# A change to a kernel

A Trainium2 kernel in raw Bass. Each change is traced through the code before it is run; then its result is given, and at the end why.

## The inputs

From the reference program:

~~~python
kernel_name = 'mk_seq_postln_d2_jaxref_r8_36e66a'
~~~

The reference program's inputs, by name, type and shape:

~~~text
L0_attn_x: float32 [4, 512, 512]
L0_attn_Wqkv: float32 [512, 384]
L0_attn_bqkv: float32 [384]
L0_attn_Wo: float32 [128, 512]
L0_attn_bo: float32 [512]
L0_ffn_gate_w: float32 [2048, 512]
L0_ffn_gate_scale: float32 [2048, 1]
L0_ffn_up_w: float32 [2048, 512]
L0_ffn_up_scale: float32 [2048, 1]
L0_ffn_down_w: float32 [512, 2048]
L0_ffn_down_scale: float32 [512, 1]
L1_attn_Wqkv: float32 [512, 384]
L1_attn_bqkv: float32 [384]
L1_attn_Wo: float32 [128, 512]
L1_attn_bo: float32 [512]
L1_ffn_w1: float32 [1376, 512]
L1_ffn_w2: float32 [1376, 512]
L1_ffn_w3: float32 [512, 1376]
~~~

## The kernel

This version passes the check below. Parts that the changes do not touch are left out, as marked.

~~~python
from contextlib import ExitStack
import numpy as np
import concourse.bass as bass
from concourse import mybir
F32 = mybir.dt.float32
F16 = mybir.dt.float16
BF16 = mybir.dt.bfloat16
F8 = mybir.dt.float8e4
I32 = mybir.dt.int32
ALU = mybir.AluOpType
ACT = mybir.ActivationFunctionType
AX = mybir.AxisListType
RMAX = bass.bass_isa.ReduceOp.max
P = 128
B, SEQ, H = 4, 512, 512
D = H // 4
KT = H // P
TT = SEQ // P
# ... lines 19 to 21 left out
NT1 = -(-F1 // P)
# ... lines 23 to 25 left out
BLK = 64
STRIPE = NT1 * P
SBLK = STRIPE // BLK
NSTR = 2 * KT * NT1 * P // STRIPE
PAIR = 2 * F1
PBLK = PAIR // BLK
# ... lines 32 to 39 left out
                0.33791524171829224, 0.44070982933044434, 0.5626170039176941,
                0.7229568362236023, 1.0], np.float32)
BOUNDS = (NF4[:-1] + NF4[1:]) * np.float32(0.5)
# ... lines 43 to 52 stand in the diff
        def sb(name, shape, dt=F32):
            return ctx.enter_context(nc.sbuf_tensor(name, shape, dt))
        def sem(name):
            return ctx.enter_context(nc.semaphore(name))
# ... lines 57 to 59 left out
        x_nat = sb("x_nat", [P, B * TT * H])
# ... lines 61 to 66 left out
        wqkv = sb("wqkv", [P, 1536])
# ... lines 68 to 80 left out
        tmp16 = sb("tmp16", [P, 26])
# ... lines 82 to 93 left out
        rp2 = sb("rp2", [P, 24])
        rinvp2 = sb("rinvp2", [P, 24])
        fac = sb("fac", [P, 12])
# ... lines 97 to 102 left out
        xs = view(reg_t, 10240, 2048)
# ... lines 104 to 113 left out
        nraw = view(reg_n, 0, STRIPE)
        nacc = view(reg_n, 1408, STRIPE)
        nrel = [view(reg_n, 2816 + 704 * i, 704, BF16) for i in range(2)]
# ... lines 117 to 122 left out
        wq_h = view(wqkv, 0, 768, F16)
        wq_l = view(wqkv, 768, 768, F16)
        def attn_bufs(reg, at):
            return dict(qT=view(reg, at, 512), kT=view(reg, at + 512, 512), v=view(reg, at + 1024, 512),
                        oT=view(reg, at + 1536, 512),
# ... lines 128 to 133 stand in the diff
        bufs = [attn_bufs(reg_a, 0), attn_bufs(reg_t, 5632)]
        def tq3_bank(i, part):
            return ((y_ps, bank[0:4])[i // 4])[(2 * i + part) % 4]
        bank = [ctx.enter_context(nc.psum_tensor(f"bank{i}", [P, 512], F32)) for i in range(8)]
        bank16 = [t[:, :].bitcast(F16) for t in bank]
        q_ps, k_ps, v_ps, o_ps = bank[0], bank[1], bank[2], bank[3]
        roll = bank[4:8]
        g_ps, u_ps = bank[0:2], bank[2:4]
        y_ps = bank[4:8]
# ... lines 143 to 146 left out
        s_xn = [sem(f"s_xn{i}") for i in range(B)]
        s_raw = [sem("s_raw0"), sem("s_raw1")]
        s_wraw1 = sem("s_wraw1")
        s_w1 = sem("s_w1")
        s_nraw = sem("s_nraw")
        s_out = sem("s_out")
        p_init = sem("p_init")
        p_red = sem("p_red")
        a_sum = sem("a_sum")
        a_neg = sem("a_neg")
# ... lines 157 to 161 left out
        v_rc = sem("v_rc")
        v_diag = sem("v_diag")
        v_sc1 = sem("v_sc1")
        v_init = sem("v_init")
        t_misc = sem("t_misc")
        v_misc = sem("v_misc")
        class AttnSems:
            def __init__(self, tag):
                self.q_mm = sem(tag + "_q_mm")
                self.k_mm = sem(tag + "_k_mm")
                self.v_mm = sem(tag + "_v_mm")
# ... lines 173 to 176 left out
                self.xt_mm = sem(tag + "_xt_mm")
# ... lines 178 to 185 left out
                self.xb = sem(tag + "_xb")
                self.y_rd = sem(tag + "_y_rd")
                self.ln = sem(tag + "_ln")
                self.xhi = sem(tag + "_xhi")
                self.xlo = sem(tag + "_xlo")
        class FfnSems:
            def __init__(self, tag):
# ... lines 193 to 195 left out
                self.xt_mm = sem(tag + "_xt_mm")
# ... lines 197 to 201 left out
                self.y_rd = sem(tag + "_y_rd")
                self.ln = sem(tag + "_ln")
                self.xb = sem(tag + "_xb")
                self.xcp = sem(tag + "_xcp")
                self.xhi = sem(tag + "_xhi")
                self.xlo = sem(tag + "_xlo")
        class QuantSems:
            def __init__(self, tag):
                self.xn = sem(tag + "_xn")
                self.rel = sem(tag + "_rel")
# ... lines 212 to 218 left out
        at = [AttnSems(f"a{l}") for l in range(2)]
        ff = [FfnSems(f"f{l}") for l in range(2)]
# ... lines 221 to 228 stand in the diff
            return sum(stream[i][0] == stream[n][0] for i in range(n + 1))
        w3_part = [(t, half, half * SBLK, SBLK if half == 0 else PBLK - SBLK) for t in range(2) for half in range(2)]
        def chunk_src(kind, m, c):
            if kind == "amax":
                return io["w12n"][4 * m + c], STRIPE
            return io["tern"][m][c], 2048
# ... lines 235 to 242 left out
        def _(sp):
            sp.dma_start(wqkv[:, :].rearrange("p (k f) -> p k f", k=KT), io["wqkv"][0]).then_inc(s_w0, 16)
            sp.dma_start(bcol[:, :, :], io["bcol"]).then_inc(s_const, 16)
            sp.dma_start(bv_bc[:, 0, :], io["bv"][0]).then_inc(s_const, 16)
            sp.dma_start(bv_bc[:, 1, :], io["bv"][1]).then_inc(s_const, 16)
            sp.dma_start(bo_bc[:, :], io["bo"][0]).then_inc(s_const, 16)
            sp.dma_start(wo[:, :], io["wo"][0]).then_inc(s_w0, 16)
            sp.dma_start(g_sc[:, :], io["gsc"]).then_inc(s_const, 16)
            sp.dma_start(u_sc[:, :], io["usc"]).then_inc(s_const, 16)
            sp.dma_start(sc_bc[:, :], io["dsc"]).then_inc(s_const, 16)
# ... lines 253 to 256 left out
            for n, (kind, m, c) in enumerate(stream):
                if n >= 2:
                    sp.wait_ge(chunk_user(n - 2), used_count(n - 2))
# ... lines 260 to 263 left out
                sp.dma_start(dst, src).then_inc(s_raw[n % 2], 16)
                if n in (8, 12, 16):
                    load_x(n // 4 - 1)
                if n == 10:
                    sp.dma_start(wraw1, io["wqkv1"]).then_inc(s_wraw1, 16)
            sp.wait_ge(at[0].y_mm, B * TT)
            sp.dma_start(wo[:, :], io["wo"][1]).then_inc(s_w1, 16)
            sp.wait_ge(at[0].xb, B * TT)
            sp.dma_start(bo_bc[:, :], io["bo"][1]).then_inc(s_w1, 16)
            def load_stripe(s):
                src = io["w12n"][s] if isinstance(s, int) else \
                    io["w12n"][bass.ds(s, 1), :, :].rearrange("a p f -> p (a f)")
                sp.dma_start(nraw, src).then_inc(s_nraw, 16)
            def copy_x(b):
                sp.wait_ge(ff[0].ln, b + 1)
                o = b * (TT * H)
                dst = x_nat[:, o:o + TT * H] if isinstance(b, int) else x_nat[:, bass.ds(o, TT * H)]
                sp.dma_start(dst, xs).then_inc(ff[0].xcp, 16)
            n_last = len(stream) - 1
            sp.wait_ge(v_raw, used_count(n_last))
            load_stripe(0)
            sp.wait_ge(nf.rel, NB)
            load_stripe(1)
            with sp.Fori(1, B) as b:
                sp.wait_ge(nf.rel, b * (2 * NB))
                load_stripe(b * 2)
                copy_x(b - 1)
                sp.wait_ge(nf.rel, b * (2 * NB) + NB)
                load_stripe(b * 2 + 1)
            def load_w3(c, dst, done):
                t, _, b0, nb = w3_part[c]
                sp.dma_start(dst[:, 0:nb * BLK], io["w3n"][t][:, b0 * BLK:(b0 + nb) * BLK]).then_inc(done, 16)
            sp.wait_ge(nf.rel, NSTR * NB)
            load_w3(2, am3[0], s_am3[0])
            sp.wait_ge(nf.dq, NSTR)
            load_w3(1, am3[1], s_am3[1])
            copy_x(B - 1)
            sp.wait_ge(v_am3, 2)
# ... lines 302 to 309 stand in the diff
                             x_nat[:, bass.ds(b * (TT * H), TT * H)].rearrange("p (t f) -> p t f", t=TT)
                             ).then_inc(s_out, 16)
            sp.wait_ge(s_out, 16 * B)
        @block.gpsimd
        def _(pool):
# ... lines 315 to 321 left out
            pool.wait_ge(v_init, 1)
            pool.partition_all_reduce(fac[:, 1:2], fac[:, 0:1], P, RMAX).then_inc(p_red, 1)
            def add_bo(l, b):
                a = at[l]
                for t in range(TT):
                    v = x_nat[:, (b * TT + t) * H:(b * TT + t + 1) * H]
                    pool.tensor_tensor(v, v, bo_bc[:, :], ALU.add).then_inc(a.xb, 1)
# ... lines 329 to 333 left out
            pool.partition_all_reduce(fac[:, 5:6], fac[:, 4:5], P, RMAX).then_inc(p_red, 1)
# ... lines 335 to 339 left out
            def norm_stripe(s):
                pool.wait_ge(s_nraw, 16 * (s + 1))
                v = nraw.rearrange("p (b c) -> p b c", c=BLK)
                r = rc[:, bass.ds(s * SBLK, SBLK)].unsqueeze(2).to_broadcast([P, SBLK, BLK])
                pool.tensor_tensor(v, v, r, ALU.mult).then_inc(nf.xn, 1)
            def add_x(b):
                f = ff[0]
                pool.wait_ge(f.y_rd, 4 * b + 4)
                for t in range(TT):
                    off = (b * TT + t) * H
                    xn = x_nat[:, bass.ds(off, H)] if not isinstance(b, int) else x_nat[:, off:off + H]
# ... lines 351 to 361 stand in the diff
                    if j == 1 and not first:
                        add_x(b - 1)
# ... lines 364 to 367 left out
            pool.wait_ge(v_init, 4)
            pool.partition_all_reduce(fac[:, 9:10], fac[:, 8:9], P, RMAX).then_inc(p_red, 1)
            def norm_w3(c):
                t, half, b0, nb = w3_part[c]
                if c == 0:
# ... lines 373 to 403 stand in the diff
        @block.scalar
        def _(act):
# ... lines 406 to 408 left out
            act.wait_ge(v_init, 2)
# ... lines 410 to 415 left out
            def compare(m, c):
# ... lines 417 to 422 left out
                act.drain()
                act.activation(below[i % 2], below[i % 2], ACT.Exp, scale=-BIG).then_inc(a_neg, 1)
            def q_evac(l, b):
# ... lines 426 to 428 left out
                act.activation(u["qT"], q_ps[:, :], ACT.Identity, bias=bqs[:, l:l + 1], scale=sc).then_inc(a.q_sb, 1)
            def x_hi(a, kt, src, b):
                act.activation(xh[:, kt, bass.ds(b * SEQ, SEQ)] if not isinstance(b, int) else
                               xh[:, kt, b * SEQ:(b + 1) * SEQ], src[:, :], ACT.Copy, scale=XSCALE).then_inc(a.xhi, 1)
            def attention(l):
                a, u = at[l], bufs[l]
                q_evac(l, 0)
                if l == 0:
                    act.wait_ge(a.v_mm, 1)
                    load_xT(1)
                    sum_abs(0)
                for b in range(B):
# ... lines 441 to 453 left out
                    if l == 1 and b == 0:
                        act.wait_ge(ff[0].xcp, 16 * B)
                    for kt in (0, 2):
                        act.wait_ge(a.t_mm, 4 * b + kt + 1)
                        act.activation(u["pT"][:, kt, :], roll[kt][:, :], ACT.Copy).then_inc(a.pt_a, 1)
                    if l == 0 and b + 2 < B:
                        act.wait_ge(a.v_mm, b + 2)
                        load_xT(b + 2)
                    act.wait_ge(a.o_mm, b + 1)
                    act.activation(u["oT"], o_ps[:, :], ACT.Copy).then_inc(a.o_sb, 1)
                    if b >= 1:
# ... lines 465 to 470 stand in the diff
                        for c in range(1, 4):
# ... lines 472 to 477 stand in the diff
            def relus_w3(c, k0, n):
                w = w3_part[c][3] * BLK
                for k in range(k0, k0 + n):
                    if k == 0:
                        act.wait_ge(n3.xn, c + 1)
# ... lines 483 to 489 stand in the diff
                relus_w3(0, k0, SHARE_A[b][i])
            def w3_hi(c):
                t, half, b0, nb = w3_part[c]
                w = nb * BLK
                act.wait_ge(n3.dq, c + 1)
                if half == 0:
                    wait(act, n3.tq_mm, 8 * t)
                act.activation(n3h[:, half * STRIPE:half * STRIPE + w], nacc[:, 0:w], ACT.Copy).then_inc(n3.hi, 1)
            def w3_tq_hi(i):
                t, r, s0, ns = tq3_groups[i]
                act.wait_ge(n3.tq_mm, 2 * i + 1)
                act.activation(w3h[:, s0:s0 + ns, (2 * t + r) * P:(2 * t + r + 1) * P],
                               tq3_bank(i, 0)[:, :].bitcast(F16)[:, 0:ns * P].rearrange(
                                   "p (s f) -> p s f", f=P), ACT.Copy).then_inc(n3.tq_a, 1)
            def ffn0():
# ... lines 505 to 512 left out
                def body(b, first):
                    for j in range(NT0):
                        n = b * NT0 + j
                        half = int(j >= SPLIT)
                        s = 2 * b + half
                        act.wait_ge(f.g_mm, n + 1)
# ... lines 519 to 526 stand in the diff
                            if not (first and half == 0 and k < 2):
                                act.wait_ge(nf.stt, m - 1)
                            act.activation(nrel[(k + half) % 2], nraw, ACT.Relu, scale=BIG,
                                           bias=-BIG * float(BOUNDS[k])).then_inc(nf.rel, 1)
# ... lines 531 to 536 stand in the diff
                            wait(act, f.tq_mm, 4 * sd if not (first and j == SPLIT) else 0)
                            act.activation(nhi, nacc, ACT.Copy).then_inc(nf.hi, 1)
                        if j == 2 and not first:
# ... lines 540 to 542 left out
                        if j == 6 and not first:
                            for kt, pb in enumerate((g_ps[1], u_ps[1], g_ps[0], u_ps[0])):
                                act.wait_ge(f.xt_mm, 4 * (b - 1) + kt + 1)
                                x_hi(f, kt, pb, b - 1)
                body(0, True)
                with act.Fori(1, B) as b:
                    body(b, False)
                act.wait_ge(nf.dq, NSTR)
# ... lines 551 to 559 stand in the diff
                    for j in range(NT1):
                        n = b * NT1 + j
                        act.wait_ge(f.g_mm, n + 1)
                        if not first or j >= 2:
                            act.wait_ge(f.lo, n - 1 if j else n)
                        act.activation(sring[:, j % 2, :], g_ps[j % 2][:, :], ACT.Silu,
# ... lines 566 to 571 stand in the diff
                            for c in (1, 2):
                                relus_w3(c, sum(SHARE_F[c - 1][:j]), SHARE_F[c - 1][j])
                            if j == 5:
                                w3_hi(1)
                            if j in (8, 9):
                                w3_tq_hi(2 * (j - 8))
                                w3_tq_hi(2 * (j - 8) + 1)
                    if first:
                        relus_w3(2, sum(SHARE_F[1]), NB - sum(SHARE_F[1]))
                        w3_hi(2)
                        relus_w3(3, 0, NB)
                        w3_hi(3)
# ... lines 584 to 593 left out
        def _(pe):
# ... lines 595 to 600 left out
            def project_qk(l, b):
# ... lines 602 to 604 left out
                else:
                    pe.wait_ge(ff[0].xlo, 4 * (b + 1))
# ... lines 607 to 617 left out
            def project_v(l, b):
# ... lines 619 to 629 left out
                m.then_inc(a.v_mm, 1)
            def transpose_x(src, done, banks, kts):
                for kt in kts:
                    for t in range(TT):
                        m = pe.transpose(banks[kt][:, t * P:(t + 1) * P], src[:, t * H + kt * P:t * H + (kt + 1) * P],
                                         idf[:, :])
                    m.then_inc(done, 1)
            def attention(l):
                a, u = at[l], bufs[l]
                project_qk(l, 0)
                project_v(l, 0)
                for b in range(B):
# ... lines 642 to 648 stand in the diff
                                  stop=True).then_inc(a.s_mm, 1)
                    if b + 1 < B:
# ... lines 651 to 678 left out
                                      start=(kt == 0), stop=(kt == KT - 1))
                    m.then_inc(a.o_mm, 1)
# ... lines 681 to 694 stand in the diff
                    pe.wait_ge(f.lo, n + 1)
                    pe.ldweights(hring[:, j % 4, 0:P], tile_position=(0, 0))
                    pe.wait_ge(v_tern, 12)
                    for part, ring in enumerate((hring, lring)):
                        for t in range(TT):
                            m = pe.matmul(y_ps[t][:, :], ring[:, j % 4, t * P:(t + 1) * P], td[:, j, :],
# ... lines 701 to 713 left out
                def body(b, first):
                    c0 = b * SEQ
                    for j in range(NT0):
                        n = b * NT0 + j
                        if j == 0:
                            pe.wait_ge(at[0].xlo, 4 * (b + 1))
                            pe.wait_ge(v_tern, 8)
                        for ps, w, mm, used, tqs, k in ((g_ps[j % 2], tg, f.g_mm, f.silu, nf.tq_a, 0),
# ... lines 722 to 728 left out
                            if j in (7, 8) and not first:
                                pe.wait_ge(f.xlo, 4 * (b - 1) + 2 * (j - 7) + k + 1)
                            i = 0
                            for kt in range(KT):
                                for x in (xh, xl):
                                    xv = x[:, kt, bass.ds(c0, SEQ)] if not first else x[:, kt, 0:SEQ]
                                    m = pe.matmul(ps[:, :], w[:, kt, j * P:(j + 1) * P], xv,
# ... lines 736 to 741 stand in the diff
                                    pe.wait_ge(at[0].xlo, 4 * B)
                                else:
                                    pe.wait_ge(f.y_rd, 4 * b)
# ... lines 745 to 749 left out
                        if j == 6 and not first:
                            pe.wait_ge(f.ln, b)
                            for kt, (pb, used, d) in enumerate(((g_ps[1], f.silu, 0), (u_ps[1], f.h, 0),
                                                                (g_ps[0], f.silu, 1), (u_ps[0], f.h, 1))):
                                pe.wait_ge(used, n + d)
                                transpose_x(xs, f.xt_mm, {kt: pb}, [kt])
                body(0, True)
                with pe.Fori(1, B) as b:
                    body(b, False)
# ... lines 759 to 766 stand in the diff
                    c0 = b * SEQ
                    for j in range(NT1):
                        n = b * NT1 + j
                        if j == 0:
                            pe.wait_ge(at[1].xlo, 4 * (b + 1))
                        for ps, s0, mm, used in ((g_ps[j % 2], 0, f.g_mm, f.silu),
                                                 (u_ps[j % 2], KT * NT1, f.u_mm, f.h)):
# ... lines 774 to 776 left out
                            for kt in range(KT):
                                for w, x in ((w12h, xh), (w12h, xl), (w12l, xh)):
                                    xv = x[:, kt, bass.ds(c0, SEQ)] if not first else x[:, kt, 0:SEQ]
                                    m = pe.matmul(ps[:, :], w[:, s0 + KT * j + kt, :], xv,
# ... lines 781 to 786 stand in the diff
                        if first and j == 8:
                            transpose_w3((2, 3))
                    if first:
                        for half in range(2):
                            if half:
                                pe.wait_ge(f.silu, NT1)
                                pe.wait_ge(f.h, NT1)
                                transpose_w3(range(4, 8))
                            for used in (n3.tq_a, n3.tq_d):
                                pe.wait_ge(used, 4 * (half + 1))
                            down(b, half * 2 * P, 2 * P, half)
                    else:
                        pe.wait_ge(f.y_rd, 4 * b)
                        down(b, 0, H, 1)
                def down(b, c0, w, last):
                    for j in range(NT1):
                        rows = P if j < NT1 - 1 else LASTROWS
                        pe.wait_ge(f.lo, b * NT1 + j + 1)
# ... lines 805 to 811 left out
                def transpose_w3(groups):
                    for i in groups:
                        t, r, s0, ns = tq3_groups[i]
                        if i % 4 == 0:
                            pe.wait_ge(n3.lo, 2 * t + 2)
                        for part, (src, used) in enumerate(((n3h, n3.tq_a), (n3l, n3.tq_d))):
# ... lines 818 to 822 left out
                            m.then_inc(n3.tq_mm, 1)
# ... lines 824 to 830 left out
            pe.wait_ge(nf.tq_a, 2 * NSTR)
            pe.wait_ge(nf.tq_d, 2 * NSTR)
# ... lines 833 to 836 left out
        def _(dve):
            TS, TTo, STT = dve.tensor_scalar, dve.tensor_tensor, dve.scalar_tensor_tensor
            def pow2_of(out, src):
                TS(out, src, TINY, None, ALU.max)
                dve.drain()
                o = out.bitcast(I32)
                TS(o, o, 0x7F800000, None, ALU.bitwise_and)
                dve.drain()
            def inverse_pow2(out, p2, bits):
                m = TS(out.bitcast(I32), p2.bitcast(I32), -1.0, float((254 + bits) << 23), ALU.mult, ALU.add)
                dve.drain()
                return m
            def tern(m, c):
                n = stream.index(("tern", m, c))
                chunk_wait(dve, n)
                i = 4 * m + c
                dve.wait_ge(a_neg, i + 1)
                STT(out=tern_dst(m, c), in0=raw2[n % 2], scalar=thr[:, m, 0:1], in1=below[i % 2], op0=ALU.is_ge,
                    op1=ALU.subtract, **tern_mode(m)).then_inc(v_tern, 1)
            def absmax(m, c):
                n = stream.index(("amax", m, c))
                chunk_wait(dve, n)
                k0 = (4 * m + c) * SBLK
                dve.tensor_reduce(am[:, k0:k0 + SBLK], raw2[n % 2][:, 0:STRIPE].rearrange("p (b c) -> p b c", c=BLK),
                                  AX.X, ALU.max, apply_absolute_value=True).then_inc(v_raw, 1)
# ... lines 862 to 871 left out
            def ln_stats(src):
                for t in range(TT):
                    dve.bn_stats(stats[:, t, :], src(t))
                dve.drain()
                for t in range(TT):
                    dve.bn_aggr(mv[:, t, :], stats[:, t, :])
                dve.drain()
            def ln_rsqrt():
                var, y, z = nv[:, 0, :], nv[:, 1, :], nv[:, 2, :]
                TS(var, mv[:, :, 1], EPS, None, ALU.add)
                dve.drain()
                TS(y.bitcast(I32), var.bitcast(I32), 1, None, ALU.logical_shift_right)
                dve.drain()
                TS(y.bitcast(I32), y.bitcast(I32), -1.0, float(0x5F3759DF), ALU.mult, ALU.add)
                dve.drain()
                for _ in range(3):
                    STT(out=z, in0=y, scalar=-0.5, in1=y, op0=ALU.mult, op1=ALU.mult)
                    dve.drain()
                    TTo(z, z, var, ALU.mult)
                    dve.drain()
                    STT(out=y, in0=z, scalar=1.5, in1=y, op0=ALU.add, op1=ALU.mult)
                    dve.drain()
# ... lines 894 to 897 left out
            def layernorm(src, dst, done):
                ln_stats(src)
                ln_rsqrt()
                ln_apply(src, dst, done)
            def x_lo(a, kt, src, b):
                c = slice(b * SEQ, (b + 1) * SEQ) if isinstance(b, int) else bass.ds(b * SEQ, SEQ)
                STT(out=xl[:, kt, c], in0=src[:, :], scalar=XSCALE, in1=xh[:, kt, c], op0=ALU.mult,
                    op1=ALU.subtract).then_inc(a.xlo, 1)
            def attention(l):
                a, u = at[l], bufs[l]
                def k_evac(b):
# ... lines 909 to 911 left out
                    else:
                        TS(u["kT"], k_ps[:, :], fac[:, 6:7], bcol[:, 1, 1:2], ALU.mult, ALU.add).then_inc(a.k_sb, 1)
                def v_evac(b):
                    dve.wait_ge(a.v_mm, b + 1)
# ... lines 916 to 919 left out
                    if l == 0:
                        TTo(out, src, bias, ALU.add).then_inc(a.v_sb, 1)
# ... lines 922 to 924 left out
                def tile(b):
                    return lambda t: x_nat[:, (b * TT + t) * H:(b * TT + t + 1) * H]
                k_evac(0)
                v_evac(0)
                for b in range(B):
                    for t in range(TT):
                        dve.wait_ge(a.s_mm, 4 * b + t + 1)
                        dve.tensor_reduce(nmax[:, t:t + 1], roll[t][:, :], AX.X, ALU.max, negate=True).then_inc(a.mx, 1)
                    if l == 0 and b == 1:
# ... lines 934 to 939 stand in the diff
                        thresholds()
                    if l == 0 and b >= 1:
                        tern(b - 1, 0)
# ... lines 943 to 948 left out
                    if l == 1 and b == 0:
                        dve.wait_ge(ff[0].xcp, 16 * B)
                        w3_diag()
                    for kt in (1, 3):
                        dve.wait_ge(a.t_mm, 4 * b + kt + 1)
                        dve.tensor_copy(u["pT"][:, kt, :], roll[kt][:, :]).then_inc(a.pt_d, 1)
# ... lines 955 to 957 left out
                        v_evac(b + 1)
                    if b >= 1:
# ... lines 960 to 965 stand in the diff
                        dve.wait_ge(s_wraw1, 16)
                        dve.tensor_reduce(fac[:, 4:5], wraw1, AX.X, ALU.max,
# ... lines 968 to 970 left out
                    dve.drain()
                    for t in range(TT):
                        dve.wait_ge(a.y_mm, 4 * b + t + 1)
# ... lines 974 to 987 stand in the diff
            def stt(ph, k, w, slot, m):
                dve.wait_ge(ph.rel, m + 1)
                if k == 0:
                    TS(nacc[:, 0:w], nrel[slot][:, 0:w], float(STEPS[0]), float(NF4[0]), ALU.min,
                       ALU.add).then_inc(ph.stt, 1)
                else:
                    STT(out=nacc[:, 0:w], in0=nrel[slot][:, 0:w], scalar=float(STEPS[k]), in1=nacc[:, 0:w],
                        op0=ALU.min, op1=ALU.add).then_inc(ph.stt, 1)
                dve.drain()
            def dequant(ph, scales, nb):
                v = nacc[:, 0:nb * BLK].rearrange("p (b c) -> p b c", c=BLK)
                TTo(v, v, scales.unsqueeze(2).to_broadcast([P, nb, BLK]), ALU.mult).then_inc(ph.dq, 1)
            def ffn0():
                f = ff[0]
                def nf_lo(s):
                    dve.wait_ge(nf.hi, s + 1)
                    TTo(nlo, nacc, nhi, ALU.subtract).then_inc(nf.lo, 1)
                    dve.drain()
# ... lines 1006 to 1012 left out
                def tile_of(t):
                    return xs[:, t * H:(t + 1) * H]
                def scale_y(b):
                    dve.wait_ge(f.d_mm, NT0 * (b + 1))
                    for t in range(TT):
                        TTo(tile_of(t), y_ps[t][:, :], sc_bc[:, :], ALU.mult).then_inc(f.y_rd, 1)
                def body(b, first):
                    for j in range(NT0):
                        n = b * NT0 + j
                        half = int(j >= SPLIT)
# ... lines 1023 to 1025 left out
                        STT(out=sring[:, j % 2, :], in0=u_ps[j % 2][:, :], scalar=u_sc[:, j:j + 1],
                            in1=sring[:, j % 2, :], op0=ALU.mult, op1=ALU.mult).then_inc(f.h, 1)
                        if j == SPLIT or (j == 0 and not first):
                            nf_lo(s - 1)
                        if not first:
                            if j == 1:
                                scale_y(b - 1)
                            if j == 3:
                                dve.wait_ge(f.xb, b)
                                ln_stats(tile_of)
                            if j == 4:
# ... lines 1037 to 1046 stand in the diff
                            dve.wait_ge(f.xt_mm, 4 * b)
                        if j in (SPLIT - 1, NT0 - 1):
                            cols = am[:, bass.ds(s * SBLK, SBLK)]
# ... lines 1050 to 1054 left out
                        if j == 6 and not first:
                            for kt, pb in enumerate((g_ps[1], u_ps[1], g_ps[0], u_ps[0])):
                                dve.wait_ge(f.xhi, 4 * (b - 1) + kt + 1)
                                x_lo(f, kt, pb, b - 1)
                body(0, True)
                with dve.Fori(1, B) as b:
# ... lines 1061 to 1072 stand in the diff
                    stt(n3, k, w, (c * NB + k) % 2, c * NB + k)
            def steps_a(b, i):
                k0 = sum(sum(p) for p in SHARE_A[:b]) + sum(SHARE_A[b][:i])
                steps_w3(0, k0, SHARE_A[b][i])
            def w3_dequant(c):
                t, _, b0, nb = w3_part[c]
                k0 = 8 * SBLK + t * PBLK + b0
                dequant(n3, am[:, k0:k0 + nb], nb)
            def w3_lo(c):
                _, half, _, nb = w3_part[c]
                w, cs = nb * BLK, half * STRIPE
                dve.wait_ge(n3.hi, c + 1)
                TTo(n3l[:, cs:cs + w], nacc[:, 0:w], n3h[:, cs:cs + w], ALU.subtract).then_inc(n3.lo, 1)
                dve.drain()
            def w3_tq_lo(i):
                t, r, s0, ns = tq3_groups[i]
                dve.wait_ge(n3.tq_mm, 2 * i + 2)
                dve.tensor_copy(w3l[:, s0:s0 + ns, (2 * t + r) * P:(2 * t + r + 1) * P],
                                tq3_bank(i, 1)[:, :].bitcast(F16)[:, 0:ns * P].rearrange(
                                    "p (s f) -> p s f", f=P)).then_inc(n3.tq_d, 1)
            def ffn1():
# ... lines 1094 to 1096 left out
                def residual(b):
                    dve.wait_ge(f.d_mm, NT1 * (b + 1))
# ... lines 1099 to 1102 left out
                    for t in range(TT):
                        tmp = ytmp[:, t * H:(t + 1) * H]
                        TTo(tmp, y_ps[t][:, :], sc_bc[:, :], ALU.mult).then_inc(f.y_rd, 1)
                    dve.drain()
# ... lines 1107 to 1109 left out
                    dve.drain()
                    layernorm(xv, xv, f.ln)
                    dve.drain()
                def body(b, first):
                    for j in range(NT1):
                        n = b * NT1 + j
                        dve.wait_ge(f.u_mm, n + 1)
# ... lines 1117 to 1122 stand in the diff
                            if j == 0:
                                w3_lo(0)
                            for c in (1, 2):
                                steps_w3(c, sum(SHARE_F[c - 1][:j]), SHARE_F[c - 1][j])
                            if j == 4:
                                w3_dequant(1)
                            if j == 5:
                                w3_lo(1)
                            if j in (8, 9):
                                w3_tq_lo(2 * (j - 8))
                                w3_tq_lo(2 * (j - 8) + 1)
                    if first:
                        steps_w3(2, sum(SHARE_F[1]), NB - sum(SHARE_F[1]))
                        w3_dequant(2)
                        w3_lo(2)
                        steps_w3(3, 0, NB)
                        w3_dequant(3)
                        w3_lo(3)
# ... lines 1141 to 1146 left out
            def split_wqkv1():
# ... lines 1148 to 1150 left out
                dve.wait_ge(at[0].v_mm, B)
                TS(wraw1, wraw1, fac[:, 7:8], None, ALU.mult)
                dve.drain()
                dve.tensor_copy(wq_h, wraw1)
                dve.drain()
                TTo(wq_l, wraw1, wq_h, ALU.subtract)
                TS(fac[:, 6:7], fac[:, 6:7], 2.0 ** -(WBITS + XS_BITS), None, ALU.mult)
                dve.drain()
                TS(fac[:, 7:8], fac[:, 6:7], SCALE, None, ALU.mult)
            def block_scales(c0, nr, nb, r0):
                v, n = am[:, c0:c0 + nr * nb], nr * nb
                TS(rc[:, c0:c0 + n], v, 1e-38, None, ALU.max)
                v = v.rearrange("p (r b) -> p r b", b=nb)
                dve.tensor_reduce(tmp16[:, r0:r0 + nr], v, AX.X, ALU.max)
                dve.drain()
                dve.reciprocal(rc[:, c0:c0 + n], rc[:, c0:c0 + n])
                pow2_of(rp2[:, r0:r0 + nr], tmp16[:, r0:r0 + nr])
# ... lines 1168 to 1173 stand in the diff
                    dve.wait_ge(s_am3[slot], 16 * (1 if c in (1, 2) else 2))
                    k0 = 8 * SBLK + t * PBLK + b0
                    dve.tensor_reduce(am[:, k0:k0 + nb], am3[slot][:, 0:nb * BLK].rearrange("p (b c) -> p b c", c=BLK),
                                      AX.X, ALU.max, apply_absolute_value=True).then_inc(v_am3, 1)
                dve.drain()
                block_scales(8 * SBLK, 2, PBLK, 2 * NT1)
                dve.wait_ge(p_red, 3)
                TS(fac[:, 10:11], fac[:, 9:10], TINY, None, ALU.max)
                dve.drain()
# ... lines 1183 to 1186 left out
                dve.drain()
# ... lines 1188 to 1201 left out
            dve.drain()
            dve.tensor_reduce(fac[:, 0:1], tmp16[:, 0:NT0], AX.X, ALU.max, apply_absolute_value=True
                              ).then_inc(v_init, 1)
            TS(bqs[:, 0:2], bcol[:, :, 0], SCALE, None, ALU.mult).then_inc(v_init, 1)
            dve.wait_ge(p_red, 1)
            pow2_of(fac[:, 2:3], fac[:, 1:2])
            inverse_pow2(fac[:, 3:4], fac[:, 2:3], -4)
            TS(g_sc[:, :], g_sc[:, :], 1.0 / XSCALE, None, ALU.mult)
            TS(u_sc[:, :], u_sc[:, :], 1.0 / XSCALE, fac[:, 3:4], ALU.mult, ALU.mult)
# ... lines 1211 to 1223 stand in the diff
            dve.drain()
            attention(1)
# ... lines 1226 to 1278 left out
~~~

## The check

Each version is built for the chip and then run in the instruction-level simulator with its race detector on. The run must end, and the outputs must be finite and agree with the reference within bounds. A version can fail by a data race, a semaphore race, a deadlock, NaN or inf, wrong values, a read of memory that it has not written, or a refusal by the build. The simulator fills memory that was never written with NaN and refuses most reads of bytes that still belong to an earlier tile.

## Change 1, to the kernel above

~~~diff
--- before.py
+++ after.py
@@ -43,10 +43,11 @@
 STEPS = NF4[1:] - NF4[:-1]
 NB = len(BOUNDS)
 BIG = 2.0 ** 60
+SHARE_0 = [0, 0, 0, 1, 2, 3, 3, 3, 3]
 SHARE = [[0, 1, 2, 1, 2, 2, 1, 3, 3, 0, 0, 0, 0, 0, 0, 0], [0, 0, 0, 0, 0, 0, 0, 0, 0, 0, 2, 2, 3, 3, 3, 2]]
 SPLIT = 9
 SHARE_A = [(0, 2), (2, 3), (2, 3), (0, 3)]
-SHARE_F = [[3, 3, 3, 3, 3, 0, 0, 0, 0, 0, 0], [0, 0, 0, 0, 0, 0, 3, 3, 2, 2, 3]]
+SHARE_F = [[3, 3, 3, 3, 3, 0, 0, 0, 0, 0, 0], [0, 0, 0, 0, 0, 2, 3, 3, 2, 2, 3]]
 def build(nc, io):
     ctx = ExitStack()
     with ctx:
@@ -128,6 +129,7 @@
                         pr=view(reg, at + 2048, 2048).rearrange("p (t k) -> p t k", t=TT),
                         pT=view(reg, at + 4096, 2048).rearrange("p (t q) -> p t q", t=TT))
         diag3 = view(reg_t, 11776, 2 * P)
+        nraw3 = [nraw, wqkv[:, 0:STRIPE]]
         am3 = [nraw, view(reg_n, 2816, STRIPE)]
         ytmp = view(reg_n, 0, TT * H)
         tq3_groups = [(t, r, s0, ns) for t in range(2) for r in range(2) for s0, ns in ((0, 8), (8, NT1 - 8))]
@@ -221,8 +223,9 @@
         nf = QuantSems("nf")
         n3 = QuantSems("n3")
         stream = ([("sum", m, c) for m in range(3) for c in range(4)]
-                  + [("tern", m, c) for m in range(3) for c in range(4)]
-                  + [("amax", m, c) for m in range(2) for c in range(4)])
+                  + [("tern", 0, c) for c in range(4)] + [("amax", 0, c) for c in range(2)]
+                  + [("tern", 1, c) for c in range(4)] + [("amax", 0, 2), ("amax", 0, 3), ("amax", 1, 0)]
+                  + [("tern", 2, c) for c in range(4)] + [("amax", 1, c) for c in range(1, 4)])
         def chunk_user(n):
             return {"sum": a_sum, "tern": v_tern, "amax": v_raw}[stream[n][0]]
         def used_count(n):
@@ -302,8 +305,11 @@
             load_w3(3, am3[1], s_am3[1])
             load_w3(0, am3[0], s_am3[0])
             for c in range(1, len(w3_part)):
-                sp.wait_ge(n3.rel, c * NB)
-                load_w3(c, nraw, s_nraw)
+                if c == 1:
+                    sp.wait_ge(at[1].v_mm, B)
+                else:
+                    sp.wait_ge(n3.rel, (c - 1) * NB)
+                load_w3(c, nraw3[c % 2], s_nraw)
             with sp.Fori(0, B) as b:
                 sp.wait_ge(ff[1].ln, b + 1)
                 sp.dma_start(io["out"][bass.ds(b, 1), :, :, :].rearrange("a p t f -> p (a t) f"),
@@ -351,11 +357,12 @@
                     tile = xs[:, t * H:(t + 1) * H]
                     m = pool.tensor_tensor(tile, tile, xn, ALU.add)
                 m.then_inc(f.xb, 1)
-            pool.wait_ge(v_rc, 1)
             def body(b, first):
                 for j in range(NT0):
                     lo0(b * NT0 + j, j)
-                    if j == 0:
+                    if j == (2 if first else 0):
+                        if first:
+                            pool.wait_ge(v_rc, 1)
                         norm_stripe(2 * b)
                     if j == SPLIT:
                         norm_stripe(2 * b + 1)
@@ -373,31 +380,31 @@
                     pool.wait_ge(v_rc, 2)
                 else:
                     pool.wait_ge(s_nraw, 16 * (NSTR + c))
-                v = nraw[:, 0:nb * BLK].rearrange("p (b c) -> p b c", c=BLK)
+                v = nraw3[c % 2][:, 0:nb * BLK].rearrange("p (b c) -> p b c", c=BLK)
                 k0 = 8 * SBLK + t * PBLK + b0
                 r = rc[:, k0:k0 + nb].unsqueeze(2).to_broadcast([P, nb, BLK])
                 pool.tensor_tensor(v, v, r, ALU.mult).then_inc(n3.xn, 1)
             pool.wait_ge(s_w1, 32)
-            pool.wait_ge(ff[0].xcp, 16 * B)
             for b in range(B):
+                pool.wait_ge(ff[0].xcp, 16 * (b + 1))
                 pool.wait_ge(ff[0].xlo, 4 * (b + 1))
                 add_bo(1, b)
                 if b == 0:
                     norm_w3(0)
+                if b == B - 1:
+                    norm_w3(1)
             def body1(b, first):
                 f = ff[1]
-                if first:
-                    norm_w3(1)
                 for j in range(NT1):
                     n = b * NT1 + j
                     pool.wait_ge(f.hi, n + 1)
                     pool.tensor_tensor(hl1[:, j, :], sring[:, j % 2, :],
                                        hh1[:, j, :], ALU.subtract).then_inc(f.lo, 1)
                     if first:
-                        if j == 5:
+                        if j == 0:
                             norm_w3(2)
-                if first:
-                    norm_w3(3)
+                        if j == 6:
+                            norm_w3(3)
             body1(0, True)
             with pool.Fori(1, B) as b:
                 body1(b, False)
@@ -465,6 +472,8 @@
                         for kt in range(KT):
                             act.wait_ge(a.xt_mm, 4 * (b - 1) + kt + 1)
                             x_hi(a, kt, roll[kt], b - 1)
+                    elif l == 1:
+                        last_x_hi(ff[0])
                     if l == 0 and b == 0:
                         sum_abs(2)
                     if l == 0 and b >= 1:
@@ -472,6 +481,7 @@
                             compare(b - 1, c)
                     if l == 1:
                         relu_a(b, 1)
+            def last_x_hi(a):
                 for kt in range(KT):
                     act.wait_ge(a.xt_mm, 4 * (B - 1) + kt + 1)
                     x_hi(a, kt, roll[kt], B - 1)
@@ -483,7 +493,7 @@
                     m = c * NB + k
                     if m >= 2:
                         act.wait_ge(n3.stt, m - 1)
-                    act.activation(nrel[m % 2][:, 0:w], nraw[:, 0:w], ACT.Relu, scale=BIG,
+                    act.activation(nrel[m % 2][:, 0:w], nraw3[c % 2][:, 0:w], ACT.Relu, scale=BIG,
                                    bias=-BIG * float(BOUNDS[k])).then_inc(n3.rel, 1)
             def relu_a(b, i):
                 k0 = sum(sum(p) for p in SHARE_A[:b]) + sum(SHARE_A[b][:i])
@@ -519,8 +529,9 @@
                         wait(act, f.lo, n - 1 if not first or j >= 2 else 0)
                         act.activation(sring[:, j % 2, :], g_ps[j % 2][:, :], ACT.Silu,
                                        scale=g_sc[:, j:j + 1]).then_inc(f.silu, 1)
-                        k0 = sum(SHARE[half][:j])
-                        for k in range(k0, k0 + SHARE[half][j]):
+                        share = SHARE_0 if first and half == 0 else SHARE[half]
+                        k0 = sum(share[:j])
+                        for k in range(k0, k0 + share[j]):
                             if k == 0:
                                 act.wait_ge(nf.xn, s + 1)
                             m = s * NB + k
@@ -531,6 +542,8 @@
                         act.wait_ge(f.h, n + 1)
                         wait(act, f.d_mm, n - 3 if not first or j >= 4 else 0)
                         act.activation(hring[:, j % 4, :], sring[:, j % 2, :], ACT.Copy).then_inc(f.hi, 1)
+                        if first and j == 1:
+                            last_x_hi(at[0])
                         if j == SPLIT or (j == 0 and not first):
                             sd = s - 1
                             act.wait_ge(nf.dq, sd + 1)
@@ -551,9 +564,6 @@
                 act.wait_ge(f.tq_mm, 4 * (NSTR - 1))
                 act.activation(nhi, nacc, ACT.Copy).then_inc(nf.hi, 1)
                 tq_hi(NSTR - 1, NT0 - 1)
-                for kt in range(KT):
-                    act.wait_ge(f.xt_mm, 4 * (B - 1) + kt + 1)
-                    x_hi(f, kt, y_ps[kt], B - 1)
             def ffn1():
                 f = ff[1]
                 def body(b, first):
@@ -566,6 +576,8 @@
                                        scale=g1_sc[:, j:j + 1]).then_inc(f.silu, 1)
                         act.wait_ge(f.h, n + 1)
                         act.activation(hh1[:, j, :], sring[:, j % 2, :], ACT.Copy).then_inc(f.hi, 1)
+                        if first and j == 1:
+                            last_x_hi(at[1])
                         if first:
                             if j == 0:
                                 w3_hi(0)
@@ -642,7 +654,7 @@
                     pe.wait_ge(a.q_sb, b + 1)
                     pe.wait_ge(a.k_sb, b + 1)
                     if l == 1 and b == 0:
-                        pe.wait_ge(ff[0].xlo, 4 * B)
+                        pe.wait_ge(ff[0].y_rd, 4 * B)
                     for t in range(TT):
                         wait(pe, a.y_rd, 4 * (b - 1) + t + 1)
                         pe.matmul(roll[t][:, :], u["qT"][:, t * P:(t + 1) * P], u["kT"], start=True,
@@ -681,14 +693,20 @@
                     if b >= 1:
                         pe.wait_ge(a.ln, b)
                         transpose_x(x_nat[:, (b - 1) * TT * H:b * TT * H], a.xt_mm, roll, range(KT))
+                    elif l == 1:
+                        pe.wait_ge(ff[0].xcp, 16 * B)
+                        transpose_x(x_nat[:, (B - 1) * TT * H:B * TT * H], ff[0].xt_mm, roll, range(KT))
                     pe.wait_ge(a.o_sb, b + 1)
                     for t in range(TT):
+                        if l == 1 and b == 0:
+                            pe.wait_ge(ff[0].xlo, 4 * (B - 1) + t + 1)
                         wait(pe, a.xlo, 4 * (b - 1) + t + 1)
                         pe.matmul(roll[t][:, :], u["oT"][:, t * P:(t + 1) * P], wo[:, :], start=True,
                                   stop=True).then_inc(a.y_mm, 1)
+            def last_transpose_x(a, y_rd):
+                pe.wait_ge(y_rd, 4 * B)
                 pe.wait_ge(a.ln, B)
-                for kt in range(KT):
-                    transpose_x(x_nat[:, (B - 1) * TT * H:B * TT * H], a.xt_mm, roll, [kt])
+                transpose_x(x_nat[:, (B - 1) * TT * H:B * TT * H], a.xt_mm, roll, range(KT))
             def ffn0():
                 f = ff[0]
                 def down(n, j):
@@ -736,6 +754,8 @@
                                                   start=(i == 0), stop=(i == 2 * KT - 1))
                                     i += 1
                             m.then_inc(mm, 1)
+                        if first and j == 1:
+                            last_transpose_x(at[0], at[0].y_rd)
                         if j >= 2 or not first:
                             if j == 2:
                                 if first:
@@ -759,8 +779,6 @@
                 for j in (NT0 - 2, NT0 - 1):
                     down((B - 1) * NT0 + j, j)
                 tq(NSTR - 1, NT0 - 1, B * NT0 - 1, True)
-                pe.wait_ge(f.ln, B)
-                transpose_x(xs, f.xt_mm, y_ps, range(KT))
             def ffn1():
                 f = ff[1]
                 def body(b, first):
@@ -781,6 +799,8 @@
                                                   start=(i == 0), stop=(i == 3 * KT - 1))
                                     i += 1
                             m.then_inc(mm, 1)
+                        if first and j == 1:
+                            last_transpose_x(at[1], at[1].y_rd)
                         if first and j == 7:
                             pe.wait_ge(at[1].xlo, 4 * B)
                             transpose_w3((0, 1))
@@ -934,6 +954,10 @@
                         sums()
                     if b >= 1:
                         layernorm(tile(b - 1), tile(b - 1), a.ln)
+                    elif l == 1:
+                        xs_tile = lambda t: xs[:, t * H:(t + 1) * H]
+                        dve.wait_ge(ff[0].xb, B)
+                        layernorm(xs_tile, xs_tile, ff[0].ln)
                     if b + 1 < B:
                         k_evac(b + 1)
                     if l == 0 and b == 1:
@@ -960,6 +984,8 @@
                         for kt in range(KT):
                             dve.wait_ge(a.xhi, 4 * (b - 1) + kt + 1)
                             x_lo(a, kt, roll[kt], b - 1)
+                    elif l == 1:
+                        last_x_lo(ff[0])
                     if l == 0 and b >= 1:
                         tern(b - 1, 1)
                     if l == 0 and b == 2:
@@ -974,14 +1000,14 @@
                         dve.wait_ge(a.xb, 4 * b + t + 1)
                         STT(out=tile(b)(t), in0=roll[t][:, :], scalar=rinv[:, t:t + 1], in1=tile(b)(t), op0=ALU.mult,
                             op1=ALU.add).then_inc(a.y_rd, 1)
-                    if l == 0 and b >= 1:
+                    if l == 0 and b in (1, 2):
                         tern(b - 1, 2)
                         tern(b - 1, 3)
+                        for m, c in (((0, 0), (0, 1)), ((0, 2), (0, 3), (1, 0)))[b - 1]:
+                            absmax(m, c)
                     dve.drain()
                 layernorm(tile(B - 1), tile(B - 1), a.ln)
-                if l == 0:
-                    for c in range(4):
-                        absmax(0, c)
+            def last_x_lo(a):
                 for kt in range(KT):
                     dve.wait_ge(a.xhi, 4 * (B - 1) + kt + 1)
                     x_lo(a, kt, roll[kt], B - 1)
@@ -1037,10 +1063,20 @@
                                 ln_rsqrt()
                             if j == 5:
                                 ln_apply(tile_of, tile_of, f.ln)
+                        elif j == 0:
+                            tern(2, 2)
+                            tern(2, 3)
                         elif j == 1:
+                            last_x_lo(at[0])
+                            for c in range(1, 4):
+                                absmax(1, c)
+                            dve.drain()
+                            w12_scales()
+                        elif j == 10:
                             split_wqkv1()
-                        k0 = sum(SHARE[half][:j])
-                        for k in range(k0, k0 + SHARE[half][j]):
+                        share = SHARE_0 if first and half == 0 else SHARE[half]
+                        k0 = sum(share[:j])
+                        for k in range(k0, k0 + share[j]):
                             stt(nf, k, STRIPE, (k + half) % 2, s * NB + k)
                         if j == 9 and not first:
                             dve.wait_ge(f.xcp, b * 16)
@@ -1061,12 +1097,7 @@
                     body(b, False)
                 nf_lo(NSTR - 1)
                 scale_y(B - 1)
-                dve.wait_ge(f.xb, B)
-                layernorm(tile_of, tile_of, f.ln)
                 tq_lo(NSTR - 1, NT0 - 1)
-                for kt in range(KT):
-                    dve.wait_ge(f.xhi, 4 * (B - 1) + kt + 1)
-                    x_lo(f, kt, y_ps[kt], B - 1)
             def steps_w3(c, k0, n):
                 w = w3_part[c][3] * BLK
                 for k in range(k0, k0 + n):
@@ -1117,6 +1148,8 @@
                         dve.wait_ge(f.silu, n + 1)
                         STT(out=sring[:, j % 2, :], in0=u_ps[j % 2][:, :], scalar=u1_sc[:, j:j + 1],
                             in1=sring[:, j % 2, :], op0=ALU.mult, op1=ALU.mult).then_inc(f.h, 1)
+                        if first and j == 1:
+                            last_x_lo(at[1])
                         if j == 1 and not first:
                             residual(b - 1)
                         if first:
@@ -1168,6 +1201,12 @@
                 inverse_pow2(rinvp2[:, r0:r0 + nr], rp2[:, r0:r0 + nr], WBITS)
                 TTo(v, v, rinvp2[:, r0:r0 + nr].unsqueeze(2).to_broadcast([P, nr, nb]), ALU.mult).then_inc(v_rc, 1)
                 dve.drain()
+            def w12_scales():
+                block_scales(0, 2 * NT1, 8, 0)
+                TTo(tmp16[:, 0:NT1], rp2[:, 0:NT1], rp2[:, NT1:2 * NT1], ALU.mult)
+                dve.drain()
+                dve.tensor_reduce(fac[:, 8:9], tmp16[:, 0:NT1], AX.X, ALU.max).then_inc(v_init, 1)
+                dve.drain()
             def w3_scales():
                 for slot, c in ((1, 1), (0, 2), (1, 3), (0, 0)):
                     t, _, b0, nb = w3_part[c]
@@ -1211,13 +1250,6 @@
             TS(sc_bc[:, :], sc_bc[:, :], fac[:, 2:3], 2.0 ** 4, ALU.mult, ALU.mult).then_inc(v_init, 1)
             dve.drain()
             attention(0)
-            for c in range(4):
-                absmax(1, c)
-            dve.drain()
-            block_scales(0, 2 * NT1, 8, 0)
-            TTo(tmp16[:, 0:NT1], rp2[:, 0:NT1], rp2[:, NT1:2 * NT1], ALU.mult)
-            dve.drain()
-            dve.tensor_reduce(fac[:, 8:9], tmp16[:, 0:NT1], AX.X, ALU.max).then_inc(v_init, 1)
             ffn0()
             dve.memset(n3h[:, PAIR:NATW], 0.0)
             dve.memset(n3l[:, PAIR:NATW], 0.0)
~~~

### Trace

1. Hunks in order.
   - Constants: `SHARE_0` is new; `SHARE_F[1][5]` goes 0 to 2.
   - `nraw3 = [nraw, wqkv[:, 0:STRIPE]]`.
   - `stream` is reordered.
   - SP: w3 loads alternate over `nraw3` on `s_nraw`, with new waits.
   - Pool: the `v_rc` wait moves to j=2, `xcp` is waited per b, and `norm_w3(1..3)` move.
   - ACT: `last_x_hi` moves for at[0], ff[0] and at[1]; relus read `nraw3`.
   - PE: `last_transpose_x` moves to j=1 of each ffn; the ff[0] transpose moves into attention(1) b=0 (banks 4-7).
   - DVE: the last ff[0] layernorm, the `last_x_lo` calls, terns and absmaxes, `w12_scales` and `split_wqkv1` move.

2. Shares. `SHARE_0` = 1+2+3+3+3+3 = 15 = NB over j=0..8. ACT and DVE use the same `first and half == 0` test, so rel and stt counts pair. `SHARE_F[1]` was 3+3+2+2+3 = 13 with 2 left over; now it is 15 and the tail call has n=0. Totals close.

3. Stream order. DVE b=1: tern 0,0..3, absmax 0,0 and 0,1. b=2: tern 1,0..3, absmax 0,2, 0,3, 1,0. b=3: tern 2,0 and 2,1. ffn0 j=0: tern 2,2 and 2,3. j=1: absmax 1,1..3. That is the stream's order. `v_raw` still reaches 8 before `load_stripe(0)`. Where `below` and `raw2` sit is left out.

4. Can ffn0 start hang? PE j=0 needs `at[0].xlo` 4 and `v_tern` 8, both from attention(0). `last_transpose_x` waits `y_rd` 16 and `ln` 4, both posted before DVE enters ffn0. Banks 4-7 are next written by `down` at j=2, behind `pe.wait_ge(at[0].xlo, 4 * B)`. DVE posts those at j=1 after ACT's `last_x_hi`. No cycle. Pool reaches `v_rc` at j=2 after issuing lo 0, 1 and 2; DVE's `w12_scales` at j=1 needs nothing later from Pool. `v_init` 4 is posted there too.

5. `split_wqkv1` moves from j=1 to j=10. It writes `wq_h` and `wq_l` in `wqkv` after `at[0].v_mm` B. The placement of `wraw1` is left out, so an overlap with later scratch cannot be decided.

6. ff[0] tail. DVE layernorms `xs` in attention(1) b=0 after `ff[0].xb` B. `xs` is reg_t 10240..12288; `bufs[1]` pT is 5632+4096 = 9728..11776 and `diag3` starts at 11776, so both overlap it. Are they written while `copy_x(3)` reads? ACT and DVE each wait `ff[0].xcp` 16*B before pT or `w3_diag`. The copy waits `ff[0].ln` 4, posted earlier on DVE. Scores and pr at 7680..9728 miss `xs`. PE's score matmuls into roll wait `ff[0].y_rd` 16, which covers `y_ps`. The y matmul into `roll[t]` waits ff[0].xlo 12+t+1. Closed.

7. The per-copy wait `pool.wait_ge(ff[0].xcp, 16 * (b + 1))`: could two copies be in flight? DVE waits `f.xcp, b * 16` at j=9 before the next `xs` contents, so copy b-1 lands before copy b is issued. Clean.

8. `nraw3[1]` is `wqkv` columns 0..1407, over `wq_h` (0..767) and part of `wq_l`. Load c=1 waits `at[1].v_mm` 4. The final projection is project_v(1,3), and matmuls complete in program order, so both halves are dead. Load c=2 into `nraw` waits n3.rel 15, so part 0's relus are finished. Load c=3 waits n3.rel 30. Bytes are safe.

9. The counter of those loads. Load 1 raises `s_nraw` from 128 to 144, load 2 from 144 to 160. `norm_w3(1)` waits 16*(8+1) = 144. Is load 1 known complete when load 2 is issued? Load 2 waits n3.rel 15, the part 0 relus (SHARE_A sum 2+5+5+3), which depend on `n3.xn` 1 only. Before the change the wait was 30, which included part 1's relus and so its norm. Now no printed wait on SP follows load 1's landing. The Trainium skill's DMA page says two DMAs in flight on one semaphore can fill each other's count. Load 1 is issued near attention b=2 and load 2 only after b=3's relus, so overlap is unlikely in time, though unordered. This is a possible semaphore race.
   Load 3: rel 30 needs ACT at j=3 or 4, which waits `f.lo` 2. Pool posts that after `norm_w3(2)`'s wait of 160, so load 3 is ordered.

10. Part 1 to part 2 over `nacc` in ffn1's first body. Part 1: `SHARE_F[0]` gives 3 each at j=0..4, rel 16..30; DVE's `w3_dequant(1)` at j=4 posts n3.dq 2.
    At j=5 ACT runs `relus_w3(2, 0, 2)` and then `w3_hi(1)`. DVE at j=5 runs `steps_w3(2, 0, 2)` and only afterwards `w3_lo(1)`.
    Does a step touch `nacc`? At k=0 `stt` does `TS(nacc[:, 0:w], nrel[slot][:, 0:w], ...)`, a full overwrite, after `dve.wait_ge(ph.rel, m + 1)` = 31. k=1 updates it again after rel 32.

11. Is the overwrite held behind part 1's readers? `w3_hi(1)` reads `nacc[:, 0:w]` on ACT after `n3.dq` 2; its signal is `n3.hi`. DVE tests `n3.hi` 2 only inside `w3_lo(1)`, after both steps. The `steps_w3` loop goes straight to `stt`, with no wait on hi. ACT cannot be ahead either: rel 31 and 32 are issued before `w3_hi(1)` in its strict FIFO. m=30 and 31 wait only `n3.stt` 29 and 30, already given by part 1. So DVE's TS and STT writes of `nacc` and ACT's Copy read are unordered.

12. Consequence: n3h columns 1408.. and `n3l` from `TTo(..., nacc, n3h, subtract)` take part 2's partial sums instead of part 1's dequantized weights. With the old share of 0 at j=5, `w3_lo(1)` came first and part 2's first step came at j=6. Part 0 still has the correct shape: `w3_lo(0)` stands before `steps_w3(1, ...)` at j=0. This fault stands on every schedule.

13. Remaining: `norm_w3(3)` at Pool j=6 needs load 3 (rel 30, given by ACT j=4). Part 3's relus come after the loop. No hang. `last_transpose_x(at[1])` at j=1 fills banks 4-7 before `transpose_w3((0, 1))` at j=7, which waits `at[1].xlo` 16.

14. Weighing: the `nacc` overwrite at j=5 is unordered with ACT's read and also destroys the values, so the race detector should report it. The shared `s_nraw` count is met earlier but depends on how strictly unordered increments are judged. The forecast is a data race on `nacc`, with the semaphore race second and wrong values as the underlying damage.

Verdict before the run: it fails with a data race (chance of passing: 4 in 100).

### Result

The version failed with a semaphore race.

~~~text
SemaphoreRace: SP (I-185) increments semaphore 111:s_nraw from 144 to 160 and is not ordered after Pool (I-457)'s wait for it >= 144, which can be met by SP (I-183) (incremented it to 144) and also by this update: on hardware the wait may pass after either.
~~~

## Trying a fix

Step 9 found it: SP I-183 is load 1 (`s_nraw` 144), I-185 load 2 (160), Pool I-457 is `norm_w3(1)`'s wait; `n3.xn` 2 must precede load 2. Step 11's separate `nacc` fault is mended as well, by putting `w3_lo(1)` before part 2's steps.

~~~diff
--- before.py
+++ after.py
@@ -310,4 +310,5 @@
                 else:
                     sp.wait_ge(n3.rel, (c - 1) * NB)
+                    sp.wait_ge(n3.xn, c)
                 load_w3(c, nraw3[c % 2], s_nraw)
             with sp.Fori(0, B) as b:
@@ -1156,10 +1157,10 @@
                             if j == 0:
                                 w3_lo(0)
+                            if j == 5:
+                                w3_lo(1)
                             for c in (1, 2):
                                 steps_w3(c, sum(SHARE_F[c - 1][:j]), SHARE_F[c - 1][j])
                             if j == 4:
                                 w3_dequant(1)
-                            if j == 5:
-                                w3_lo(1)
                             if j in (8, 9):
                                 w3_tq_lo(2 * (j - 8))
~~~

`n3.xn` 2 follows Pool's wait for 144, so load 2 is ordered after it; `n3.xn` 3 does the same for load 3. Neither norm awaited needs the load it holds back. `w3_lo(1)` now waits `n3.hi` 2 before part 2 overwrites `nacc`; ACT's two relus before `w3_hi(1)` need only `n3.stt` 29 and 30, so no cycle forms. Left-out buffer placements in ffn1 remain the main risk. Chance of passing: 84 in 100.

The patched version passed the check.

The pass shows that both patched places together satisfy the check; neither was run alone, and the patched version was not run on a chip. The patch cures both orders. It gives up any overlap of loads 1 and 2; a semaphore per `nraw3` buffer could keep it. `n3.xn` 3 before load 3 repeats order that rel 30 already gave. "need only `n3.stt` 29 and 30" is false: the first relu also waits `n3.xn` 3.

## Why change 1 failed

An increment that a wait does not count is safe when it is ordered after the wait, or after the increments that the wait counted. Load 2 had neither order. Before the change, rel 30 needed part 1's relus, hence Pool past its wait. The Trainium skill's DMA page asks for one semaphore per in-flight slot.

The second rule follows from the code: part 2 may overwrite `nacc` only after part 1's last readers.

A chip could be harmed: partial completions of both loads can add up to 144 while part 1 is still landing, so Pool would scale stale bytes. No chip run tested this.

The trace in hindsight. Step 9 found the pair and the arithmetic, then weakened it with "unlikely in time, though unordered". Step 14 put it second because it "depends on how strictly unordered increments are judged". The check names a race detector, so missing order is enough, whatever the gap. SP issues load 2 before the fault of steps 10 to 12 can arise, since part 2's first relu waits `n3.xn` 3, which Pool posts only after load 2 has landed. Step 14 itself says that the shared count is met earlier, yet it ranked the `nacc` fault first, so the verdict named the wrong kind of failure.

Step 9's "j=3 or 4" is also loose: rel 30 comes only at j=4, though the order it claims for load 3 holds. Step 11's "wait only `n3.stt` 29 and 30" leaves out m=30's wait for `n3.xn` 3.

The `nacc` fault of steps 10 to 12 follows from the printed code, but no run showed it. Step 12 is too broad on one point. `n3l` is wrong on every schedule, because both steps precede `w3_lo(1)`; what `n3h` takes depends on when ACT's copy runs.

To carry over. When a change double-buffers DMA loads and relaxes the wait before the next load, check that each later load's increment on a shared semaphore is still ordered after the consumer's wait for the earlier count, or after the increments which that wait counts. Treat an increment with neither order as a failure of this check, however far apart in time the loads are.
